# Hidden-layer block quantisation in the feed-forward tiles: exponent and magic-number computation divided between the vector and scalar engines, with a fused scale-and-add for rounding

A Trainium2 kernel in raw Bass, reviewed for correctness before it was run.

## The reference

~~~python
import numpy as np
import jax
import jax.numpy as jnp
def _softmax(x, axis=-1):
    return jax.nn.softmax(x, axis=axis)
def _gelu(x):
    return jax.nn.gelu(x, approximate=True)
def _silu(x):
    return jax.nn.silu(x)
def _sigmoid(x):
    return jax.nn.sigmoid(x)
def _layernorm(x, axis=-1, eps=1e-05):
    m = jnp.mean(x, axis=axis, keepdims=True)
    v = jnp.var(x, axis=axis, keepdims=True)
    return (x - m) / jnp.sqrt(v + eps)
def _scatter_add(tgt, idx, src, axis=0):
    return tgt.at[idx].add(src)
def _segment_sum(src, seg, n):
    return jax.ops.segment_sum(src, seg, n)
kernel_name = 'mk_xattn_ffn_d1_seqx_r4_0b0915'
def setup_inputs(seed: int=0):
    np.random.seed(seed)
    _w = jnp.asarray
    def _rec_inputs():
        import jax
        import jax.numpy as jnp
        _rk = jax.random.key(seed)
        x = -0.0002928 + 1 * jax.random.normal(jax.random.fold_in(_rk, 1), (16, 128, 256), jnp.float32)
        _lenS = 128 - jax.random.randint(jax.random.fold_in(_rk, 7), (16,), 0, max(1, 128 // 4) + 1, jnp.int32)
        _lenS2 = 128 - jax.random.randint(jax.random.fold_in(_rk, 8), (16,), 0, max(1, 128 // 4) + 1, jnp.int32)
        _ctx_1024P = jax.random.normal(jax.random.fold_in(_rk, 11), (16, 16, 256), jnp.float32)
        _ctx_1024c = jax.random.dirichlet(jax.random.fold_in(_rk, 511), 0.3 * jnp.ones((16,), jnp.float32), (16, 128))
        _ctx_1024t = jnp.einsum('bsk,bkd->bsd', _ctx_1024c, _ctx_1024P)
        _ctx_1024t = _ctx_1024t * jax.lax.rsqrt(jnp.mean(jnp.square(_ctx_1024t)) + 1e-12) * 0.953939
        ctx_1024 = -1.39393e-06 + 0.999914 * (_ctx_1024t + 0.3 * jax.random.normal(jax.random.fold_in(_rk, 611), (16, 128, 256), jnp.float32))
        return (x, ctx_1024)
    x, ctx_1024 = _rec_inputs()
    def _L0_xattn_setup():
        import jax, jax.numpy as jnp
        import numpy as np
        N_HEADS = 16
        EMBED = 256
        HEAD_DIM = EMBED // N_HEADS
        key = jax.random.key(seed)
        ks = jax.random.split(key, 11)
        B, S, E = (2, 512, EMBED)
        s = 1.0 / np.sqrt(E)
        return {'q': jax.random.normal(ks[0], (B, S, E), jnp.float32), 'k': jax.random.normal(ks[1], (B, S, E), jnp.float32), 'v': jax.random.normal(ks[2], (B, S, E), jnp.float32), 'Wq': jax.random.normal(ks[3], (E, E), jnp.float32) * s, 'bq': jax.random.normal(ks[4], (E,), jnp.float32) * s, 'Wk': jax.random.normal(ks[5], (E, E), jnp.float32) * s, 'bk': jax.random.normal(ks[6], (E,), jnp.float32) * s, 'Wv': jax.random.normal(ks[7], (E, E), jnp.float32) * s, 'bv': jax.random.normal(ks[8], (E,), jnp.float32) * s, 'Wp': jax.random.normal(ks[9], (E, E), jnp.float32) * s, 'bp': jax.random.normal(ks[10], (E,), jnp.float32) * s}
    _L0_xattn_all = _L0_xattn_setup()
    _L0_xattn_in = {k: v for k, v in _L0_xattn_all.items() if k in ('Wq', 'bq', 'Wk', 'bk', 'Wv', 'bv', 'Wp', 'bp')}
    del _L0_xattn_all
    def _L0_ffn_setup():
        import jax, jax.numpy as jnp
        import numpy as np
        B, S, N_EMBD = (4, 1024, 256)
        HIDDEN = 4 * N_EMBD
        M_BITS_FC = 3
        M_BITS_PROJ = 3
        BLOCK_K = 32
        def block_quant(v, m_bits, bk):
            *lead, K = v.shape
            vb = v.reshape(*lead, K // bk, bk)
            amax = jnp.max(jnp.abs(vb), axis=-1, keepdims=True)
            tiny = jnp.asarray(2.0 ** (-126), v.dtype)
            e = jnp.floor(jnp.log2(jnp.maximum(amax, tiny)))
            scale = jnp.exp2(e - m_bits)
            q = jnp.round(vb / scale) * scale
            q = vb + jax.lax.stop_gradient(q - vb)
            return q.reshape(v.shape)
        def lowprec_linear(x, w, b, m_bits, bk):
            xq = block_quant(x, m_bits, bk)
            wq = block_quant(w, m_bits, bk)
            return jnp.einsum('bsk,nk->bsn', xq, wq) + b
        key = jax.random.key(seed)
        k0, k1, k2 = jax.random.split(key, 3)
        x = jax.random.normal(k0, (B, S, N_EMBD), jnp.float32)
        w_fc = jax.random.normal(k1, (HIDDEN, N_EMBD), jnp.float32) * (1.0 / np.sqrt(N_EMBD))
        b_fc = jnp.zeros((HIDDEN,), jnp.float32)
        w_proj = jax.random.normal(k2, (N_EMBD, HIDDEN), jnp.float32) * (1.0 / np.sqrt(HIDDEN))
        b_proj = jnp.zeros((N_EMBD,), jnp.float32)
        return {'x': x, 'w_fc': w_fc, 'b_fc': b_fc, 'w_proj': w_proj, 'b_proj': b_proj}
    _L0_ffn_all = _L0_ffn_setup()
    _L0_ffn_in = {k: v for k, v in _L0_ffn_all.items() if k in ('w_fc', 'b_fc', 'w_proj', 'b_proj')}
    del _L0_ffn_all
    return {'x': x, 'ctx_1024': ctx_1024, 'L0_xattn_Wq': _L0_xattn_in['Wq'], 'L0_xattn_bq': _L0_xattn_in['bq'], 'L0_xattn_Wk': _L0_xattn_in['Wk'], 'L0_xattn_bk': _L0_xattn_in['bk'], 'L0_xattn_Wv': _L0_xattn_in['Wv'], 'L0_xattn_bv': _L0_xattn_in['bv'], 'L0_xattn_Wp': _L0_xattn_in['Wp'], 'L0_xattn_bp': _L0_xattn_in['bp'], 'L0_ffn_w_fc': _L0_ffn_in['w_fc'], 'L0_ffn_b_fc': _L0_ffn_in['b_fc'], 'L0_ffn_w_proj': _L0_ffn_in['w_proj'], 'L0_ffn_b_proj': _L0_ffn_in['b_proj']}
def reference(x, ctx_1024, L0_xattn_Wq, L0_xattn_bq, L0_xattn_Wk, L0_xattn_bk, L0_xattn_Wv, L0_xattn_bv, L0_xattn_Wp, L0_xattn_bp, L0_ffn_w_fc, L0_ffn_b_fc, L0_ffn_w_proj, L0_ffn_b_proj):
    import jax
    import jax.numpy as jnp
    def _L0_xattn_ref(q, k, v, Wq, bq, Wk, bk, Wv, bv, Wp, bp):
        import jax, jax.numpy as jnp
        import numpy as np
        N_HEADS = 16
        EMBED = 256
        HEAD_DIM = EMBED // N_HEADS
        B, Sq, E = q.shape
        Skv = k.shape[1]
        qh = q @ Wq.T + bq
        kh = k @ Wk.T + bk
        vh = v @ Wv.T + bv
        qh = qh.reshape(B, N_HEADS, Sq, HEAD_DIM)
        kh = kh.reshape(B, N_HEADS, Skv, HEAD_DIM)
        vh = vh.reshape(B, N_HEADS, Skv, HEAD_DIM)
        scale = 1.0 / jnp.sqrt(jnp.float32(HEAD_DIM))
        scores = jnp.einsum('bhqd,bhkd->bhqk', qh, kh) * scale
        causal = jnp.triu(jnp.ones((Sq, Sq), bool), k=1)
        scores = jnp.where(causal, -jnp.inf, scores)
        attn = jax.nn.softmax(scores, axis=-1)
        out = jnp.einsum('bhqk,bhkd->bhqd', attn, vh)
        out = out.reshape(B, Sq, E)
        return out @ Wp.T + bp
    def _L0_ffn_ref(x, w_fc, b_fc, w_proj, b_proj):
        import jax, jax.numpy as jnp
        import numpy as np
        B, S, N_EMBD = (4, 1024, 256)
        HIDDEN = 4 * N_EMBD
        M_BITS_FC = 3
        M_BITS_PROJ = 3
        BLOCK_K = 32
        def block_quant(v, m_bits, bk):
            *lead, K = v.shape
            vb = v.reshape(*lead, K // bk, bk)
            amax = jnp.max(jnp.abs(vb), axis=-1, keepdims=True)
            tiny = jnp.asarray(2.0 ** (-126), v.dtype)
            e = jnp.floor(jnp.log2(jnp.maximum(amax, tiny)))
            scale = jnp.exp2(e - m_bits)
            q = jnp.round(vb / scale) * scale
            q = vb + jax.lax.stop_gradient(q - vb)
            return q.reshape(v.shape)
        def lowprec_linear(x, w, b, m_bits, bk):
            xq = block_quant(x, m_bits, bk)
            wq = block_quant(w, m_bits, bk)
            return jnp.einsum('bsk,nk->bsn', xq, wq) + b
        h = lowprec_linear(x, w_fc, b_fc, M_BITS_FC, BLOCK_K)
        h = jax.nn.gelu(h, approximate=False)
        return lowprec_linear(h, w_proj, b_proj, M_BITS_PROJ, BLOCK_K)
    x = x + _L0_xattn_ref(_layernorm(x, axis=-1), ctx_1024, ctx_1024, L0_xattn_Wq, L0_xattn_bq, L0_xattn_Wk, L0_xattn_bk, L0_xattn_Wv, L0_xattn_bv, L0_xattn_Wp, L0_xattn_bp)
    x = x + _L0_ffn_ref(_layernorm(x, axis=-1), L0_ffn_w_fc, L0_ffn_b_fc, L0_ffn_w_proj, L0_ffn_b_proj)
    return x
_drawn_inputs = setup_inputs
def setup_inputs(seed=0):
    import zlib
    import numpy as np
    out = dict(_drawn_inputs(seed))
    spreads = {'L0_ffn_b_fc': (0.0, 0.1), 'L0_ffn_b_proj': (0.0, 0.1)}
    factors = {}
    for name, (base, spread) in spreads.items():
        noise = np.random.default_rng([zlib.crc32(name.encode()), seed]).standard_normal(out[name].shape)
        drawn = base * np.exp(spread * noise) if base else spread * noise
        out[name] = jnp.asarray(drawn.astype(out[name].dtype))
    for name, factor in factors.items():
        out[name] = (out[name] * factor).astype(out[name].dtype)
    return out
~~~

## The kernel before

This version passed the check below.

Parts that the change does not touch are left out, as marked.

~~~python
from contextlib import ExitStack
import concourse.bass as bass
from concourse import mybir
B, S, E = 16, 128, 256
NH, HD = 16, 16
HID, BLK, MBITS = 1024, 32, 3
P = 128
RPH = S // NH
NJ = E // HD
NPAIR = B // 2
PT = 2 * S
KC = E // P
EPS = 1e-5
BIG = 1e30
SCALE = HD ** -0.5
TINY = 2.0 ** -126
MAGIC = 1.5 * 2.0 ** (23 - MBITS)
NG, NM = 4, 4
NW = 4
def build_program(nc, x, ctx, Wq, bq, Wk, bk, Wv, bv, Wp, bp, w_fc, b_fc, w_proj, b_proj, out):
    f32, bf16, i32 = mybir.dt.float32, mybir.dt.bfloat16, mybir.dt.int32
    ALU, ACT, AX = mybir.AluOpType, mybir.ActivationFunctionType, mybir.AxisListType
    x_v = x.rearrange("b s e -> s b e")
    ctx_v = ctx.rearrange("b s e -> s b e")
    out_v = out.rearrange("b s e -> s b e")
    es = ExitStack()
    with es:
        def sb(name, shape, dt=f32):
            return es.enter_context(nc.sbuf_tensor(name, shape, dt))
        def sem(name):
            return es.enter_context(nc.semaphore(name))
        ident_f = sb("ident_f", [P, P])
        ident_b = sb("ident_b", [P, P], bf16)
        ones_b = sb("ones_b", [65, P], bf16)
        mask_q = sb("mask_q", [P, 2, P], bf16)
        col_i = sb("col_i", [P, P], i32)
        col_f = sb("col_f", [P, P])
        colt_i = sb("colt_i", [P, P], i32)
        colt_f = sb("colt_f", [P, P])
        row_i = sb("row_i", [P, 1], i32)
        row_lo = sb("row_lo", [P, 1], i32)
        row_hi = sb("row_hi", [P, 1], i32)
        row_f = sb("row_f", [P, 1])
        rlo_f = sb("rlo_f", [P, 1])
        rhi_f = sb("rhi_f", [P, 1])
# ... lines 46 to 52 left out
        BP, BF, BO, BN = 0, E, E + HID, 2 * E + HID
# ... lines 54 to 56 left out
        bpart = sb("bpart", [65, BN], bf16)
        fc_rows = sb("fc_rows", [P, HID // P, E])
        pj_rows = sb("pj_rows", [P, KC, HID])
        fc_q = sb("fc_q", [P, HID // P, E], bf16)
        pj_q = sb("pj_q", [P, KC, HID], bf16)
        wfcT = sb("wfcT", [P, KC, HID], bf16)
        wpjT = sb("wpjT", [P, HID // P, E], bf16)
        w_amax = sb("w_amax", [P, HID * KC // BLK // 4])
        w_exp = sb("w_exp", [P, HID * KC // BLK // 4])
        w_mag = [sb(f"w_mag{n}", [P, HID * KC // BLK]) for n in range(2)]
        X = sb("X", [P, B, E])
        XQ = sb("XQ", [P, B, E], bf16)
# ... lines 69 to 77 left out
        QS = [sb(f"QS{n}", [P, NJ // KC * P]) for n in range(2)]
        KS = [sb(f"KS{n}", [P, NJ // KC * P]) for n in range(2)]
        QC = [sb(f"QC{n}", [P, 2 * NM, P]) for n in range(2)]
        VS = [sb(f"VS{n}", [P, NJ // KC * P // 2]) for n in range(2)]
# ... lines 82 to 84 left out
        V1 = [sb(f"V1{n}", [P, NM, NG, 2, 2 * HD]) for n in range(2)]
        negm = sb("negm", [P, 4, 2, 2])
        prob = sb("prob", [P, 4, 2, 2, P])
        probT = sb("probT", [P, 4, 2, 2, P])
        oT = sb("oT", [P, NJ, 2, 4, RPH])
        oden = [sb(f"oden{n}", [P, NG, KC, 2, P // NG]) for n in range(2)]
        lden = sb("lden", [P, KC * 2 * P])
        rden = sb("rden", [P, KC * 2 * P])
        den1 = sb("den1", [P, 2 * PT // NG // NM])
        rden1 = sb("rden1", [P, 2 * PT // NG // NM])
        off1 = lden
        off2 = sb("off2", [P, KC * 2 * P])
        nout = sb("nout", [P, KC * 2 * P])
        onrm = sb("onrm", [P, KC, 2, P])
        st2 = sb("st2", [P, 2, 6])
        mv2 = sb("mv2", [P, 2, 2])
        ve2 = sb("ve2", [P, 2])
        rs2 = sb("rs2", [P, 2])
        xn2 = sb("xn2", [P, 2, E])
        xr2 = sb("xr2", [P, 2, E])
        x_amax = sb("x_amax", [P, 2 * E // BLK])
        x_exp = sb("x_exp", [P, 2 * E // BLK])
        x_mag = sb("x_mag", [P, 2 * E // BLK])
        xqT = [sb(f"xqT{n}", [P, KC, P], bf16) for n in range(2)]
        hrn = [sb(f"hrn{n}", [P, HID]) for n in range(2)]
        hq = [sb(f"hq{n}", [P, HID], bf16) for n in range(2)]
        h_amax = sb("h_amax", [P, HID // BLK])
        h_exp = sb("h_exp", [P, HID // BLK])
        h_mag = [sb(f"h_mag{n}", [P, HID // BLK]) for n in range(2)]
        hqT = [sb(f"hqT{n}", [P, HID // P, P], bf16) for n in range(2)]
        res = [m[:, 0:E] for m in full[0:2]]
        s_banks = es.enter_context(nc.psum_tensor("s_banks", [P, NG, 512], f32))
        bank = [s_banks[:, n, :] for n in range(NG)]
        bank += [es.enter_context(nc.psum_tensor(f"bank{n}", [P, 512], f32)) for n in range(4, 8)]
        t_bank, work0, work1, out_b = bank[4:8]
        down_b, exp_b = bank[6], bank[7]
        names = """x0_in x1_in x_in c0_in c1_in wq_in wk_in wv_in wp_in bias_in brow_in fc_in pj_in
            iota v1_set qs_set warm perm_set row_cast col_cast row_bits wT_in wT_out wp_permuted b_parts b_moved ones_set
            bpart_set bn1 ag1 eps1 pow1 xn_ready tx_done tx_copied tc_done tc_copied
            proj_done proj_copied q_stacked k_stacked v_stacked q_apart bias_scaled
            s_done max_done exp_done pt_done pt_copied av_done v_done v_copied
            o_copied o_moved den_moved rden_out rden_moved lden_done rden_done newton onrm_done y_done y_copied
            bn2 ag2 eps2 pow2 xn2_done amax2 exp2 mag2 round2 xq_done
            w_amax_done w_exp_done w_mag_done w_round fc_ready wtr_done wtr_copied
            tq_done tq_copied f1_done gelu_done h_amax_done h_exp_done h_mag_done h_round hq_done
            th_done th_copied f2_done f2_copied res_done last_res stored0 stored1""".split()
        sm = {n: sem(n) for n in names}
        def quant_exp(eng, dst, src):
            return eng.tensor_scalar(dst.bitcast(i32), src.bitcast(i32), 0x7F800000, None, ALU.bitwise_and)
        def quant_mag(eng, dst, src):
            return eng.tensor_scalar(dst, src, TINY, MAGIC, ALU.max, ALU.mult)
        LAST_OUT = 5
        def hid_b(par):
            return s_banks[:, 2 * par:2 * par + 2, :]
        def apart():
            nc.vector.memset(tick[:, :], 0.0)
        def blocks(ap):
            return ap.rearrange("p (k b) -> p k b", b=BLK)
        def spread(ap, n):
            return ap.unsqueeze(2).to_broadcast([P, n, BLK])
        def v_heads(m):
            return slice(m, m + NM * (P - 1) + 1, NM)
        def y_bank(p):
            return out_b if p == NPAIR - 1 else work1 if p > NPAIR - 4 else work0
        def c_bank(p):
            return out_b if p == 0 else work1
        def x_bank(p):
            return t_bank if p == 0 else work1
        def proj_bank(p, t):
            return work0 if p else (work0, work1, out_b)[t]
        def half_bank(n):
            return bank[5 - n]
        def weight_bank(n):
            return work1 if n == 1 else work0
        def q_bank(t):
            return work0[:, t * P:(t + 1) * P] if t < 2 else t_bank[:, 0:P]
        def pt_bank(k):
            return t_bank
        block = es.enter_context(nc.Block())
        scratch = nc.dram_tensor("rden_scratch", (NG * 8 * P,), f32, kind="Internal").ap()
        def steps(eng, step):
            for i in range(NPAIR):
                step(i, i % 2, i == 0, i == NPAIR - 1)
        def ahead(i):
            return type(i) is not int or i < NPAIR - 2
        def tiles(eng, tile):
            for t in range(B):
                tile(t, t % 2, t == 0, t == B - 1)
        @block.sync
        def _(sp):
# ... lines 175 to 183 left out
            sp.dma_start(wp_rows[:, :, :], Wp.rearrange("(a p) e -> p a e", p=P)).then_inc(sm["wp_in"], 16)
            for bb, at, w in ((bp, BP, E), (b_fc, BF, HID), (b_proj, BO, E)):
                sp.dma_start(b_rows[at // P:(at + w) // P, :], bb.rearrange("(r n) -> r n", n=P)).then_inc(sm["brow_in"], 16)
            def stack_rows(p, par, t):
# ... lines 188 to 212 left out
            def move_out(p):
                sp.wait_ge(sm["o_copied"], 2 * p + 2)
                if p:
                    sp.wait_ge(sm["onrm_done"], p)
# ... lines 217 to 222 left out
            def move_last():
                sp.wait_ge(sm["o_copied"], 2 * NPAIR)
                sp.wait_ge(sm["onrm_done"], NPAIR - 1)
                for g in range(NG):
# ... lines 227 to 272 left out
        def _(act):
# ... lines 274 to 333 left out
            copy_tc(1)
            def exps(k):
                act.wait_ge(sm["max_done"], k + 1)
                if k >= 4:
# ... lines 338 to 344 left out
            def invert(p):
# ... lines 346 to 350 left out
                act.wait_ge(sm["lden_done"], p + 1)
                nc.scalar.activation(rden[:, :], lden[:, :], ACT.Exp, scale=-1.0).then_inc(sm["rden_done"], 1)
            def copy_tq(t, par):
                act.wait_ge(sm["tq_done"], t + 1)
# ... lines 355 to 360 left out
            def copy_weights(n):
                act.wait_ge(sm["wtr_done"], n + 1)
                dst = wfcT if n < 2 else wpjT
                d = dst[:, :, :].rearrange("p a e -> p (a e)")[:, (n % 2) * HID:(n % 2 + 1) * HID]
                nc.scalar.copy(d, weight_bank(n)[:, :].bitcast(bf16)).then_inc(sm["wtr_copied"], 1)
            def copy_out(i, b):
# ... lines 367 to 369 left out
                nc.scalar.copy(oT[:, :, b, :, :],
                               out_b[:, :].rearrange("p (k j r) -> p j k r", j=NJ, r=RPH))\
                    .then_inc(sm["o_copied"], 1)
            def step(i, par, first, last):
                k = 2 * NW * i
                exps(k)
                exps(k + 1)
                if not last:
                    copy_tx(i + 1)
                    copy_proj(i + 1, 0)
                else:
                    copy_weights(0)
                    copy_weights(1)
                if not first:
                    copy_out(i - 1, 1)
                exps(k + 2)
                exps(k + 3)
                copy_v(i, par)
                if not last:
                    copy_proj(i + 1, 1)
                else:
                    copy_weights(2)
                exps(k + 4)
                exps(k + 5)
                if not last:
                    copy_proj(i + 1, 2)
                else:
                    copy_weights(3)
                    invert(i - 1)
                exps(k + 6)
                exps(k + 7)
                copy_out(i, 0)
                if ahead(i):
                    copy_tc(i + 2)
                if not first and not last:
                    invert(i - 1)
                if last:
                    copy_tq(0, 0)
                    copy_tq(1, 1)
            steps(act, step)
            nc.scalar.preload_act_table_set("gelu_and_others")
            def gelu(t, par):
                for n in range(2):
                    act.wait_ge(sm["f1_done"], 2 * t + n + 1)
                    nc.scalar.activation(bank[2 * par + n][:, :], bank[2 * par + n][:, :],
                                         ACT.Gelu).then_inc(sm["gelu_done"], 1)
            gelu(0, 0)
            copy_out(NPAIR - 1, 1)
            def copy_th(t, par):
                act.wait_ge(sm["th_done"], t + 1)
                if t >= 2:
                    act.wait_ge(sm["f2_done"], t - 1)
                nc.scalar.copy(hqT[par][:, :, :].rearrange("p a t -> p (a t)"),
                               bank[5][:, :].bitcast(bf16)).then_inc(sm["th_copied"], 1)
            def tile(t, par, first, last):
                if not last:
                    gelu(t + 1, 1 - par)
                if t < B - 2:
                    copy_tq(t + 2, par)
                if t >= 2:
                    copy_rows(t - 2, par)
                if not first:
                    copy_th(t - 1, 1 - par)
            def copy_rows(t, par):
                act.wait_ge(sm["f2_done"], t + 1)
                if t >= 2:
                    act.wait_ge(sm[f"stored{par}"], 8 * (t - par))
                nc.scalar.copy(res[par], down_b[:, 0:E]).then_inc(sm["f2_copied"], 1)
            tiles(act, tile)
            for n in range(2):
                act.wait_ge(sm["th_done"], B + n)
                if n == 0:
                    act.wait_ge(sm["f2_done"], B - 2)
                nc.scalar.copy(hqT[1][:, 4 * n:4 * n + 4, :].rearrange("p a t -> p (a t)"),
                               half_bank(n)[:, 0:2 * P].bitcast(bf16)).then_inc(sm["th_copied"], 1)
        @block.gpsimd
        def _(pool):
            nc.gpsimd.iota(col_i[:, :], pattern=[[1, P]], base=0, channel_multiplier=0).then_inc(sm["iota"], 1)
            nc.gpsimd.iota(colt_i[:, :], pattern=[[1, NJ], [NJ, RPH]], base=0, channel_multiplier=0).then_inc(sm["iota"], 1)
            nc.gpsimd.iota(row_i[:, :], pattern=[[0, 1]], base=0, channel_multiplier=1).then_inc(sm["iota"], 1)
            nc.gpsimd.memset(neg_half[:, :], -0.5).then_inc(sm["ones_set"], 1)
            nc.gpsimd.memset(ones_b[:, :], 1.0).then_inc(sm["ones_set"], 1)
            def power1(p):
                pool.wait_ge(sm["eps1"], p + 1)
                nc.gpsimd.tensor_tensor(rs1[:, :], ve1[:, :], neg_half[:, :], ALU.pow).then_inc(sm["pow1"], 1)
            def power2(p):
                pool.wait_ge(sm["eps2"], p + 1)
                nc.gpsimd.tensor_tensor(rs2[:, :], ve2[:, :], neg_half[:, :], ALU.pow).then_inc(sm["pow2"], 1)
            def round_rows(p):
                pool.wait_ge(sm["round2"], p + 1)
                nc.gpsimd.tensor_tensor(XQ[:, bass.ds(2 * p, 2), :].rearrange("p b (k c) -> p (b k) c", c=BLK),
                                        blocks(xr2[:, :, :].rearrange("p b e -> p (b e)")),
                                        spread(x_mag[:, :], 2 * E // BLK), ALU.subtract).then_inc(sm["xq_done"], 1)
            pool.wait_ge(sm["ones_set"], 1)
            power1(0)
            pool.wait_ge(sm["xn_ready"], 2)
            for n in range(2):
                nc.gpsimd.memset(QS[n][:, :], 0.0).then_inc(sm["qs_set"], 1)
# ... lines 468 to 471 left out
            def queries_apart(p, par):
                pool.wait_ge(sm["q_stacked"], 16 * NG * (p + 1))
                if p > 1:
                    pool.wait_ge(sm["s_done"], NW * (p - 1))
                nc.gpsimd.tensor_copy(QC[par][:, :, :].rearrange("p n (j w) -> p n j w", j=NJ // KC),
                                      QS[par][:, :].rearrange("p (j n w) -> p n j w", j=NJ // KC, n=2 * NM))\
# ... lines 478 to 481 left out
            def by_token(ap):
                return ap.rearrange("p (n g t) -> p g n t", g=NG, n=2 * KC)
            def normalise(p):
                pool.wait_ge(sm["rden_done"], p + 1)
                nc.gpsimd.tensor_tensor(by_token(off1[:, :]), by_group[1], by_group[2], ALU.mult)\
                    .then_inc(sm["newton"], 1)
                nc.gpsimd.tensor_tensor(by_token(nout[:, :]), by_group[0], by_group[2], ALU.mult)\
                    .then_inc(sm["newton"], 1)
                pool.wait_ge(sm["newton"], 3 * p + 1)
                nc.gpsimd.tensor_scalar(off2[:, :], off1[:, :], -1.0, 2.0, ALU.mult, ALU.add)\
                    .then_inc(sm["newton"], 1)
                pool.wait_ge(sm["newton"], 3 * p + 3)
                if p:
                    pool.wait_ge(sm["y_done"], p)
                nc.gpsimd.tensor_tensor(onrm[:, :, :, :].rearrange("p c b t -> p (c b t)"), off2[:, :],
                                        nout[:, :], ALU.mult).then_inc(sm["onrm_done"], 1)
            def step(i, par, first, last):
                if i > 1:
# ... lines 500 to 512 left out
                if not last:
                    queries_apart(i + 1, 1 - par)
                else:
                    normalise(i - 1)
                    power2(i - 2)
            def round_weights(u):
                n, q = divmod(u, 4)
                rows, dst = ((fc_rows, fc_q), (pj_rows, pj_q))[n]
                nb = HID * KC // BLK // 4
                some = slice(q * nb * BLK, (q + 1) * nb * BLK)
                flat = blocks(rows[:, :, :].rearrange("p a e -> p (a e)")[:, some])
                mag = spread(w_mag[n][:, q * nb:(q + 1) * nb], nb)
                pool.wait_ge(sm["w_mag_done"], u + 1)
                nc.gpsimd.tensor_tensor(flat, flat, mag, ALU.add).then_inc(sm["w_round"], 1)
                pool.wait_ge(sm["w_round"], u + 1)
                nc.gpsimd.tensor_tensor(blocks(dst[:, :, :].rearrange("p a e -> p (a e)")[:, some]), flat, mag,
                                        ALU.subtract).then_inc(sm["fc_ready"], 1)
            steps(pool, step)
            def tile(t, par, first, last):
                if t == 1:
                    round_rows(NPAIR - 3)
                if t == 3:
                    power2(NPAIR - 2)
                if t == 4:
                    round_rows(NPAIR - 2)
                if t == LAST_OUT + 1:
                    power2(NPAIR - 1)
                if t == LAST_OUT + 3:
                    round_rows(NPAIR - 1)
                parts = 2 if last else 1
                for n in range(parts):
                    pool.wait_ge(sm["h_round"], 2 * t + 2 if not last else 2 * t + 1 + n)
                    if t >= 2:
                        pool.wait_ge(sm["th_done"], t - 1)
                    some = slice(n * HID // parts, (n + 1) * HID // parts)
                    nb = HID // BLK // parts
                    nc.gpsimd.tensor_tensor(blocks(hq[par][:, some]), blocks(hrn[par][:, some]),
                                            spread(h_mag[par][:, n * nb:(n + 1) * nb], nb), ALU.subtract)\
                        .then_inc(sm["hq_done"], 1)
                if t >= 2:
                    add_res(t - 2, par)
            def add_res(t, par):
                pool.wait_ge(sm["f2_copied"], t + 1)
                nc.gpsimd.tensor_tensor(res[par], res[par], X[:, bass.ds(t, 1), :].rearrange("p o e -> p (o e)"),
                                        ALU.add).then_inc(sm["res_done"], 1)
            tiles(pool, tile)
        @block.vector
        def _(dve):
            V = nc.vector
            dve.wait_ge(sm["iota"], 3)
            V.tensor_copy(col_f[:, :], col_i[:, :]).then_inc(sm["col_cast"], 1)
            V.tensor_copy(colt_f[:, :], colt_i[:, :]).then_inc(sm["col_cast"], 1)
            V.tensor_copy(row_f[:, :], row_i[:, :]).then_inc(sm["row_cast"], 1)
            V.tensor_scalar(row_lo[:, :], row_i[:, :], RPH - 1, 4, ALU.bitwise_and,
                            ALU.logical_shift_left).then_inc(sm["row_bits"], 1)
            V.tensor_scalar(row_hi[:, :], row_i[:, :], 3, None, ALU.logical_shift_right).then_inc(sm["row_bits"], 1)
            dve.wait_ge(sm["row_bits"], 2)
            V.tensor_copy(rlo_f[:, :], row_lo[:, :]).then_inc(sm["row_cast"], 1)
            V.tensor_copy(rhi_f[:, :], row_hi[:, :]).then_inc(sm["row_cast"], 1)
            dve.wait_ge(sm["row_cast"], 3)
            V.tensor_tensor(rowt_f[:, :], rlo_f[:, :], rhi_f[:, :], ALU.add).then_inc(sm["row_cast"], 1)
            dve.wait_ge(sm["col_cast"], 2)
            V.tensor_scalar(ident_f[:, :], col_f[:, :], row_f[:, :], None, ALU.is_equal).then_inc(sm["perm_set"], 1)
            def stats1(p):
                if type(p) is int and p == 0:
                    dve.wait_ge(sm["x0_in"], 16)
                elif type(p) is int and p == 1:
                    dve.wait_ge(sm["x1_in"], 16)
                else:
                    dve.wait_ge(sm["x_in"], 16)
                for b in range(2):
# ... lines 584 to 589 left out
                dve.wait_ge(sm["ag1"], 2 * p + 2)
                V.tensor_scalar(ve1[:, :], mv1[:, :, 1], EPS, None, ALU.add).then_inc(sm["eps1"], 1)
            def norm1(p):
                dve.wait_ge(sm["pow1"], p + 1)
                if type(p) is not int or p:
                    dve.wait_ge(sm["tx_done"], p)
                for b in range(2):
                    V.tensor_scalar(xn[:, b, :], X[:, bass.ds(2 * p + b, 1), :].rearrange("p o e -> p (o e)"),
                                    mv1[:, b, 0:1], rs1[:, b:b + 1], ALU.subtract, ALU.mult)\
                        .then_inc(sm["xn_ready"], 1)
            stats1(0)
# ... lines 601 to 603 left out
            for g in range(2):
                V.tensor_scalar(mask_q[:, g, :], colt_f[:, :], rowt_f[:, :], -BIG, ALU.is_gt, ALU.mult)\
                    .then_inc(sm["ones_set"], 1)
            dve.wait_ge(sm["bias_in"], 16 * 6)
            V.tensor_scalar(bias_q[:, :], bias[:, 1, :], SCALE, None, ALU.mult).then_inc(sm["bias_scaled"], 1)
            stats1(1)
            norm1(1)
# ... lines 611 to 622 left out
            dve.wait_ge(sm["wT_in"], 4)
            V.tensor_copy(wpT[:, :, :].rearrange("p c f -> p (c f)"), bank[3][:, :]).then_inc(sm["wT_out"], 1)
            dve.wait_ge(sm["q_stacked"], 16 * NG)
            V.tensor_copy(QC[0][:, :, :].rearrange("p n (j w) -> p n j w", j=NJ // KC),
# ... lines 627 to 641 left out
            def by_token(ap):
                return ap.rearrange("p (n g t) -> p g n t", g=NG, n=2 * KC)
            def invert_last():
                dve.wait_ge(sm["den_moved"], 16 * NG)
                V.reciprocal(rden1[:, :], den1[:, :]).then_inc(sm["newton"], 1)
            def normalise_last():
# ... lines 648 to 650 left out
                V.tensor_tensor(by_token(onrm[:, :, :, :].rearrange("p c b t -> p (c b t)")), by_group[0],
                                by_group[2], ALU.mult).then_inc(sm["onrm_done"], 1)
            def residual(p):
                dve.wait_ge(sm["y_done"], p + 1)
                xp = X[:, bass.ds(2 * p, 2), :].rearrange("p b e -> p (b e)")
                V.tensor_tensor(xp, y_bank(p)[:, :], xp, ALU.add).then_inc(sm["y_copied"], 1)
            def stats2(p):
                dve.wait_ge(sm["y_copied"], p + 1)
# ... lines 659 to 666 left out
                dve.wait_ge(sm["ag2"], 2 * p + 2)
                V.tensor_scalar(ve2[:, :], mv2[:, :, 1], EPS, None, ALU.add).then_inc(sm["eps2"], 1)
            def quantise(p):
                dve.wait_ge(sm["pow2"], p + 1)
                for b in range(2):
                    V.tensor_scalar(xn2[:, b, :], X[:, bass.ds(2 * p + b, 1), :].rearrange("p o e -> p (o e)"),
                                    mv2[:, b, 0:1], rs2[:, b:b + 1], ALU.subtract, ALU.mult)\
                        .then_inc(sm["xn2_done"], 1)
                dve.wait_ge(sm["xn2_done"], 2 * p + 2)
                flat = xn2[:, :, :].rearrange("p b e -> p (b e)")
                V.tensor_reduce(x_amax[:, :], blocks(flat), axis=AX.X, op=ALU.max,
                                apply_absolute_value=True).then_inc(sm["amax2"], 1)
            def quantise_rest(p):
                flat = xn2[:, :, :].rearrange("p b e -> p (b e)")
                dve.wait_ge(sm["amax2"], p + 1)
                quant_exp(V, x_exp[:, :], x_amax[:, :]).then_inc(sm["exp2"], 1)
                dve.wait_ge(sm["exp2"], p + 1)
                if type(p) is not int or p:
                    dve.wait_ge(sm["xq_done"], p)
                quant_mag(V, x_mag[:, :], x_exp[:, :]).then_inc(sm["mag2"], 1)
                dve.wait_ge(sm["mag2"], p + 1)
                V.tensor_tensor(blocks(xr2[:, :, :].rearrange("p b e -> p (b e)")), blocks(flat),
                                spread(x_mag[:, :], 2 * E // BLK), ALU.add).then_inc(sm["round2"], 1)
            def weight_part(u):
                n, q = divmod(u, 4)
                nb = HID * KC // BLK // 4
                rows = (fc_rows, pj_rows)[n][:, :, :].rearrange("p a e -> p (a e)")
                return n, rows[:, q * nb * BLK:(q + 1) * nb * BLK], w_mag[n][:, q * nb:(q + 1) * nb], nb
            def weight_exponents(u):
                n, flat, mag, nb = weight_part(u)
                dve.wait_ge(sm[("fc_in", "pj_in")[n]], 16)
                V.tensor_reduce(w_amax[:, :], blocks(flat), axis=AX.X, op=ALU.max,
                                apply_absolute_value=True).then_inc(sm["w_amax_done"], 1)
                dve.wait_ge(sm["w_amax_done"], u + 1)
                quant_exp(V, w_exp[:, :], w_amax[:, :]).then_inc(sm["w_exp_done"], 1)
                dve.wait_ge(sm["w_exp_done"], u + 1)
                quant_mag(V, mag, w_exp[:, :]).then_inc(sm["w_mag_done"], 1)
            EXPONENTS_AT = {(0, 3): 0, (1, 0): 1, (1, 1): 2, (1, 3): 3, (2, 1): 4, (2, 3): 5, (3, 3): 6, (4, 3): 7}
            def weights_at(i, w):
# ... lines 706 to 729 left out
                maxes(k + 5)
                copy_pt(k + 3)
                if i > 2:
                    quantise_rest(i - 3)
                if ahead(i):
                    stats1(i + 2)
                weights_at(i, 2)
                if last:
                    residual(i - 2)
                maxes(k + 6)
                copy_pt(k + 4)
                maxes(k + 7)
                copy_pt(k + 5)
                if ahead(i):
                    norm1(i + 2)
                weights_at(i, 3)
                if last:
                    stats2(i - 2)
            steps(dve, step)
            copy_pt(2 * NW * NPAIR - 2)
            quantise(NPAIR - 3)
            copy_pt(2 * NW * NPAIR - 1)
            def tile(t, par, first, last):
                if t == LAST_OUT + 1:
                    residual(NPAIR - 1)
                    stats2(NPAIR - 1)
                dve.wait_ge(sm["gelu_done"], 2 * t + 2)
                V.tensor_reduce(h_amax[:, :].rearrange("p (n k) -> p n k", n=2),
                                hid_b(par).rearrange("p n (k b) -> p n k b", b=BLK), axis=AX.X, op=ALU.max,
                                apply_absolute_value=True).then_inc(sm["h_amax_done"], 1)
                dve.wait_ge(sm["h_amax_done"], t + 1)
                if t == 1:
                    dve.wait_ge(sm["o_copied"], 2 * NPAIR)
                exps = h_exp[:, :] if t in (0, LAST_OUT) else exp_b[:, 0:HID // BLK]
                quant_exp(V, exps, h_amax[:, :]).then_inc(sm["h_exp_done"], 1)
                dve.wait_ge(sm["h_exp_done"], t + 1)
                if t >= 2:
                    dve.wait_ge(sm["hq_done"], t - 1)
                quant_mag(V, h_mag[par][:, :], exps).then_inc(sm["h_mag_done"], 1)
                if t == 0:
                    quantise_rest(NPAIR - 3)
                if t == 2:
                    residual(NPAIR - 2)
                if t in (3, LAST_OUT + 2):
                    quantise(NPAIR - 2 + t // LAST_OUT)
                    quantise_rest(NPAIR - 2 + t // LAST_OUT)
                dve.wait_ge(sm["h_mag_done"], t + 1)
                for n in range(2):
                    V.tensor_tensor(blocks(hrn[par][:, 512 * n:512 * n + 512]), blocks(bank[2 * par + n][:, :]),
                                    spread(h_mag[par][:, 512 // BLK * n:512 // BLK * (n + 1)], 512 // BLK), ALU.add)\
                        .then_inc(sm["h_round"], 1)
                if t == 2:
                    stats2(NPAIR - 2)
                if t == LAST_OUT - 1:
                    normalise_last()
                if t == 1:
                    invert_last()
            tiles(dve, tile)
            for t in range(B - 2, B):
                par = t % 2
                dve.wait_ge(sm["f2_done"], t + 1)
                dve.wait_ge(sm[f"stored{par}"], 8 * (t - par))
                V.tensor_tensor(res[par], down_b[:, 0:E], X[:, bass.ds(t, 1), :].rearrange("p o e -> p (o e)"),
                                ALU.add).then_inc(sm["last_res"], 1)
        @block.tensor
        def _(pe):
            T = nc.tensor
            def by_rows(to, k, b):
                return to[:, k * PT:(k + 1) * PT].rearrange("p (g b w) -> p g b w", g=NG, b=2)[:, :, b]
            def trans_x(p):
                pe.wait_ge(sm["xn_ready"], 2 * p + 2)
                if p:
                    pe.wait_ge(sm["tc_copied"], p + 1)
                for b in range(2):
                    for k in range(KC):
                        ins = T.transpose(by_rows(x_bank(p), k, b), xn[:, b, P * k:P * k + P], ident_f[:, :])
                ins.then_inc(sm["tx_done"], 1)
# ... lines 807 to 816 left out
            def project(p, t):
# ... lines 818 to 821 left out
                if t == 0 and p > 3:
                    pe.wait_ge(sm["y_copied"], p - 3)
                src = xnT if t == 1 else cT
                for c in range(KC):
                    for k in range(KC):
                        ins = T.matmul(proj_bank(p, t)[:, c * PT:(c + 1) * PT], wT[:, t, k, c, :], src[:, k, :],
                                       start=(k == 0), stop=(k == KC - 1))
                ins.then_inc(sm["proj_done"], 1)
            def trans_w(n):
                pe.wait_ge(sm[("wk_in", "wq_in", "wv_in")[n]], 32)
                for k in range(KC):
                    for c in range(KC):
                        ins = T.transpose(bank[n][:, (KC * k + c) * P:(KC * k + c + 1) * P],
                                          w_rows[:, n, c, P * k:P * k + P], ident_f[:, :])
                ins.then_inc(sm["wT_in"], 1)
            pe.wait_ge(sm["ones_set"], 2)
            def keep_busy(to, count):
                for n in range(count):
                    ins = T.matmul(to[:, 0:P], ones_b[:, :], ones_b[:, :], start=True, stop=True)
                ins.then_inc(sm["warm"], 1)
            keep_busy(bank[3], 40)
            pe.wait_ge(sm["perm_set"], 1)
            trans_c(0, 0)
            trans_w(0)
            keep_busy(bank[3], 6)
            trans_w(1)
            trans_x(0)
# ... lines 849 to 855 left out
            for c in range(KC):
                for a in range(KC):
                    ins = T.transpose(bank[3][:, (KC * c + a) * P:(KC * c + a + 1) * P],
                                      wp_perm[:, a, c, :], ident_f[:, :])
            ins.then_inc(sm["wT_in"], 1)
            trans_c(1, 1)
            keep_busy(bank[0], 40)
            def scores(i, w, par):
                if w == 0:
# ... lines 865 to 880 left out
            def transpose_probs(k):
                pe.wait_ge(sm["exp_done"], k + 1)
                if k:
                    pe.wait_ge(sm["pt_copied"], k if pt_bank(k) is t_bank else k - 1)
                for u in range(2):
                    for s in range(2):
# ... lines 887 to 898 left out
            def attend(i, w):
# ... lines 900 to 902 left out
                if w % 2 == 0 and (w or i):
                    pe.wait_ge(sm["o_copied"], 2 * i + w // 2)
                for s in range(2):
                    b, m = divmod(2 * w + s, NM)
# ... lines 907 to 910 left out
            def project_out(p):
# ... lines 912 to 918 left out
                else:
                    pe.wait_ge(sm["o_copied"], 2 * NPAIR)
                for b in range(2):
                    o = y_bank(p)[:, b * E:(b + 1) * E]
# ... lines 923 to 1031 left out
            def trans_h(t, par):
                pe.wait_ge(sm["hq_done"], t + 1)
                if t == 0:
                    pe.wait_ge(sm["tq_copied"], 2)
# ... lines 1036 to 1066 left out
            def half_of_last(n):
                pe.wait_ge(sm["hq_done"], B + n)
                if n == 0:
                    pe.wait_ge(sm["th_copied"], B - 1)
# ... lines 1071 to 1084 left out
_INS = ['x', 'ctx_1024', 'L0_xattn_Wq', 'L0_xattn_bq', 'L0_xattn_Wk', 'L0_xattn_bk', 'L0_xattn_Wv', 'L0_xattn_bv',
        'L0_xattn_Wp', 'L0_xattn_bp', 'L0_ffn_w_fc', 'L0_ffn_b_fc', 'L0_ffn_w_proj', 'L0_ffn_b_proj']
def kernel(**inputs):
# ... lines 1088 to 1093 left out
    for name in _INS:
        a = np.ascontiguousarray(inputs[name])
        arrays[f"in_{name}"] = a
        args.append(nc.dram_tensor(f"in_{name}", a.shape, mb.dt.from_np(a.dtype), kind="ExternalInput").ap())
    args.append(nc.dram_tensor("out_0", (B, S, E), mb.dt.float32, kind="ExternalOutput").ap())
# ... lines 1099 to 1102 left out
~~~

## The change

The change shortens the vector engine's chain in each feed-forward tile. One two-op bit instruction turns the block maximum into 1.5·2^e. A `scalar_tensor_tensor` then multiplies that by 2^20 and adds the GELU output, so rounding no longer waits for a separate magnitude instruction. The scalar engine builds the same magnitude in `h_mag` for the subtraction on GpSimd. The block maxima take over the spare PSUM space that held the exponents, and the exponents move to two SBUF buffers.

~~~diff
--- before.py
+++ after.py
@@ -14,8 +14,9 @@
 BIG = 1e30
 SCALE = HD ** -0.5
 TINY = 2.0 ** -126
 MAGIC = 1.5 * 2.0 ** (23 - MBITS)
+RAISE = 2.0 ** (23 - MBITS)
 NG, NM = 4, 4
 NW = 4
 def build_program(nc, x, ctx, Wq, bq, Wk, bk, Wv, bv, Wp, bp, w_fc, b_fc, w_proj, b_proj, out):
     f32, bf16, i32 = mybir.dt.float32, mybir.dt.bfloat16, mybir.dt.int32
@@ -108,9 +109,9 @@
         xqT = [sb(f"xqT{n}", [P, KC, P], bf16) for n in range(2)]
         hrn = [sb(f"hrn{n}", [P, HID]) for n in range(2)]
         hq = [sb(f"hq{n}", [P, HID], bf16) for n in range(2)]
         h_amax = sb("h_amax", [P, HID // BLK])
-        h_exp = sb("h_exp", [P, HID // BLK])
+        h_exp = [sb(f"h_exp{n}", [P, HID // BLK]) for n in range(2)]
         h_mag = [sb(f"h_mag{n}", [P, HID // BLK]) for n in range(2)]
         hqT = [sb(f"hqT{n}", [P, HID // P, P], bf16) for n in range(2)]
         res = [m[:, 0:E] for m in full[0:2]]
         s_banks = es.enter_context(nc.psum_tensor("s_banks", [P, NG, 512], f32))
@@ -130,8 +131,11 @@
             th_done th_copied f2_done f2_copied res_done last_res stored0 stored1""".split()
         sm = {n: sem(n) for n in names}
         def quant_exp(eng, dst, src):
             return eng.tensor_scalar(dst.bitcast(i32), src.bitcast(i32), 0x7F800000, None, ALU.bitwise_and)
+        def half_up(eng, dst, src):
+            return eng.tensor_scalar(dst.bitcast(i32), src.bitcast(i32), 0x7F800000, 0x00400000, ALU.bitwise_and,
+                                     ALU.bitwise_or)
         def quant_mag(eng, dst, src):
             return eng.tensor_scalar(dst, src, TINY, MAGIC, ALU.max, ALU.mult)
         LAST_OUT = 5
         def hid_b(par):
@@ -139,8 +143,12 @@
         def apart():
             nc.vector.memset(tick[:, :], 0.0)
         def blocks(ap):
             return ap.rearrange("p (k b) -> p k b", b=BLK)
+        def h_exps(t):
+            return h_exp[t % 2][:, :]
+        def h_maxima(t):
+            return h_amax[:, :] if t in (0, LAST_OUT) else exp_b[:, 0:HID // BLK]
         def spread(ap, n):
             return ap.unsqueeze(2).to_broadcast([P, n, BLK])
         def v_heads(m):
             return slice(m, m + NM * (P - 1) + 1, NM)
@@ -425,12 +433,18 @@
                 if not last:
                     gelu(t + 1, 1 - par)
                 if t < B - 2:
                     copy_tq(t + 2, par)
+                magic(t, par)
                 if t >= 2:
                     copy_rows(t - 2, par)
                 if not first:
                     copy_th(t - 1, 1 - par)
+            def magic(t, par):
+                act.wait_ge(sm["h_exp_done"], t + 1)
+                if t >= 2:
+                    act.wait_ge(sm["hq_done"], t - 1)
+                nc.scalar.activation(h_mag[par][:, :], h_exps(t), ACT.Copy, scale=RAISE).then_inc(sm["h_mag_done"], 1)
             def copy_rows(t, par):
                 act.wait_ge(sm["f2_done"], t + 1)
                 if t >= 2:
                     act.wait_ge(sm[f"stored{par}"], 8 * (t - par))
@@ -541,8 +555,9 @@
                     round_rows(NPAIR - 1)
                 parts = 2 if last else 1
                 for n in range(parts):
                     pool.wait_ge(sm["h_round"], 2 * t + 2 if not last else 2 * t + 1 + n)
+                    pool.wait_ge(sm["h_mag_done"], t + 1)
                     if t >= 2:
                         pool.wait_ge(sm["th_done"], t - 1)
                     some = slice(n * HID // parts, (n + 1) * HID // parts)
                     nb = HID // BLK // parts
@@ -753,31 +768,32 @@
                 if t == LAST_OUT + 1:
                     residual(NPAIR - 1)
                     stats2(NPAIR - 1)
                 dve.wait_ge(sm["gelu_done"], 2 * t + 2)
-                V.tensor_reduce(h_amax[:, :].rearrange("p (n k) -> p n k", n=2),
+                if t == 1:
+                    dve.wait_ge(sm["o_copied"], 2 * NPAIR)
+                V.tensor_reduce(h_maxima(t).rearrange("p (n k) -> p n k", n=2),
                                 hid_b(par).rearrange("p n (k b) -> p n k b", b=BLK), axis=AX.X, op=ALU.max,
                                 apply_absolute_value=True).then_inc(sm["h_amax_done"], 1)
                 dve.wait_ge(sm["h_amax_done"], t + 1)
-                if t == 1:
-                    dve.wait_ge(sm["o_copied"], 2 * NPAIR)
-                exps = h_exp[:, :] if t in (0, LAST_OUT) else exp_b[:, 0:HID // BLK]
-                quant_exp(V, exps, h_amax[:, :]).then_inc(sm["h_exp_done"], 1)
-                dve.wait_ge(sm["h_exp_done"], t + 1)
+                exps = h_exps(t)
                 if t >= 2:
-                    dve.wait_ge(sm["hq_done"], t - 1)
-                quant_mag(V, h_mag[par][:, :], exps).then_inc(sm["h_mag_done"], 1)
+                    dve.wait_ge(sm["h_mag_done"], t - 1)
+                half_up(V, exps, h_maxima(t)).then_inc(sm["h_exp_done"], 1)
                 if t == 0:
                     quantise_rest(NPAIR - 3)
                 if t == 2:
                     residual(NPAIR - 2)
                 if t in (3, LAST_OUT + 2):
                     quantise(NPAIR - 2 + t // LAST_OUT)
                     quantise_rest(NPAIR - 2 + t // LAST_OUT)
-                dve.wait_ge(sm["h_mag_done"], t + 1)
+                dve.wait_ge(sm["h_exp_done"], t + 1)
+                if t >= 2:
+                    dve.wait_ge(sm["hq_done"], t - 1)
                 for n in range(2):
-                    V.tensor_tensor(blocks(hrn[par][:, 512 * n:512 * n + 512]), blocks(bank[2 * par + n][:, :]),
-                                    spread(h_mag[par][:, 512 // BLK * n:512 // BLK * (n + 1)], 512 // BLK), ALU.add)\
+                    V.scalar_tensor_tensor(blocks(hrn[par][:, 512 * n:512 * n + 512]),
+                                           spread(exps[:, 512 // BLK * n:512 // BLK * (n + 1)], 512 // BLK), RAISE,
+                                           blocks(bank[2 * par + n][:, :]), ALU.mult, ALU.add)\
                         .then_inc(sm["h_round"], 1)
                 if t == 2:
                     stats2(NPAIR - 2)
                 if t == LAST_OUT - 1:
~~~

## The check

The check is the build for the chip, then a run in the instruction-level simulator with its race detector on. The run must end, and the outputs must be finite and agree with the reference within bounds. The ways it can end:

A. it passes
B. a data race: two accesses to the same memory (SBUF, PSUM or DRAM) that nothing orders, a PSUM bank conflict among them
C. a semaphore race: a wait that different increments can meet, or an increment or clear that is not ordered with a wait and can change what the wait sees
D. deadlock or hang: instructions wait on each other for ever, whether the build finds the cycle, the simulator stops, or the run times out
E. NaN or inf turns up in an output or on the way
F. wrong values: finite, but they differ from the reference by more than the check allows
G. a read of memory that was never written or still holds another tile's data, or an access out of bounds
H. the build refuses the kernel: no space, an operand or instruction that the hardware rules do not allow, or a check of the builder such as low-precision accumulation
I. the chip stops the program with an error

## The review, before the run

**Numerics.** `half_up` gives (amax & 0x7F800000) | 0x00400000, which is 1.5·2^e. Multiplied by `RAISE` = 2^20 it equals the old `MAGIC`·2^e exactly. The fp32 spacing there is 2^(e-3), so the add still rounds half to even at the reference's step. ACT's Copy with a power-of-two scale gives the identical number, so GpSimd subtracts what DVE added. The `TINY` clamp is gone, but a zero maximum now yields 2^-127, which is harmless.

**Operand rules.** `scalar_tensor_tensor` has `exps` in SBUF and only `bank[2 * par + n]` in PSUM. This respects the one-PSUM-input limit of the Trainium skill's PSUM page. The reduce writes fp32 to PSUM, which is allowed. Two integer ops in one `tensor_scalar` already occur in `row_lo`. GpSimd reads only SBUF.

**`h_exp[par]`.** `half_up(t)` writes it. The STT and `magic(t)` read it, both behind `h_exp_done >= t+1`. Reuse after `magic(t-2)` is covered by `h_mag_done >= t-1`. The STT of t-2 is earlier on the same engine, and DVE's `h_amax_done >= t+1` wait on the later reduce covers it.

**`h_mag[par]`.** ACT writes it after `hq_done >= t-1`, so GpSimd tiles 0..t-2 are finished. GpSimd reads it after `h_mag_done >= t+1`. `magic` runs in all 16 tiles, once each, and is now the only incrementer. The last tile's two halves both wait for 16.

**`hrn[par]`.** The `hq_done >= t-1` wait moved down but still precedes the STT writes. GpSimd still waits for `h_round`.

**`exp_b` (bank 7, also `out_b`).**
- Tile 1: `o_copied >= 16` now precedes the reduce, the first write there.
- Tiles 0 and 5 use `h_amax`.
- Tile 4: DVE waits for `h_exp_done >= 5` before the STT and `normalise_last`. The last projection reads `onrm`, so its bank-7 write comes after that read.
- Tile 6: `residual(7)` reads the bank, and `stats2(7)` waits on `y_copied` before the reduce overwrites it.
- Tile to tile: `half_up(t-1)` has been waited for before the next reduce.

**Deadlock.** GpSimd tile t now needs `magic(t)`, which on ACT follows `gelu(t+1)` and `copy_tq(t+2)`. A cycle would need PE to issue `trans_h(t)` before f1(t+1) or the transpose for t+2. `trans_h` fills all of bank 5 every tile, so for t ≥ 1 it must already wait for `copy_th(t-1)`. That copy already followed `gelu(t+1)` and `copy_tq(t+2)` in the passing version, so PE must already issue both first. Tile 0 follows the same loop body on ACT, and likely the same order on PE.

`magic(t)` also delays `copy_rows(t-2)` and `copy_th(t-1)` until DVE reaches `half_up(t)`. In tiles 2, 3 and 7, `residual` or `quantise` comes after `half_up`, so nothing new blocks there. `half_up`'s own wait on `magic(t-2)` is already met, because `gelu(t)` follows that call on ACT.

**Least trusted place: tile 6.** `residual(7)` waits for `y_done >= 8` ahead of `half_up(6)`. ACT therefore holds `copy_th(5)` and `copy_rows(4)` until the last output projection is done. PE must issue that projection before the down-projection of tile 5 and before `trans_h(6)`. Its place on PE is not shown. `onrm` is ready at the end of DVE tile 4, and `LAST_OUT = 5` together with the bank-7 avoidance in tile 5 puts the projection in PE tile 5. The down-projection of tile 5 needs `copy_th(5)`, which is in ACT tile 6. A projection placed later than that would have stalled or deadlocked the old pipeline.

**Space.** One more [128, 32] fp32 buffer costs 128 bytes per partition. The full SBUF total is not visible, but this is small. No semaphore is added.

Chances: A 0.87, B 0.03, C 0.01, D 0.05, E 0.005, F 0.01, G 0.005, H 0.02, I 0.00.

Forecast: A

## The result

The version passed the check. It also gave the right result on a Trainium2 chip.

## An earlier try

An earlier version of this change failed with a data race:

~~~text
RaceCondition: Single-core race (core 0)
WRITE(hrn1) without proper synchronization with prior op READ(hrn1) which is Pool instruction #92, but this WRITE is only synchronized with Pool instructions through #91.
Prior Instruction I-1459 :  PL TensorTensor wait:S[th_done]>=2 out=[dt.bfloat16@hq1_set:[[1024, 128], [1, 1024]]] in=[dt.float32@hrn1_set:[[1024, 128], [1, 1024]], dt.float32@h_mag1_set:[[32, 128], [1, 32], [0, 32]]] op=AluOpType.subtract  update:S[hq_done]++1
Current Instruction I-2264 : DVE TensorScalarPtr wait:S[h_exp_done]>=6 out=[dt.float32@hrn1_set:[[1024, 128], [1, 512]]] in=[dt.float32@h_exp1_set:[[32, 128], [1, 16], [0, 32]], 1048576, dt.float32@s_banks_set+1024:[[2048, 128], [1, 512]]] op0=AluOpType.mult reverse0=False op1=AluOpType.add reverse1=False apply_transpose=False is_tensor_scalar_addr=False is_scalar_tensor_tensor=True is_tensor_tensor_scan=False negate_second_output=False  update:S[h_round]++1
~~~

From that version to this one:

~~~diff
--- before.py
+++ after.py
@@ -138,38 +138,38 @@
         def quant_mag(eng, dst, src):
             return eng.tensor_scalar(dst, src, TINY, MAGIC, ALU.max, ALU.mult)
         LAST_OUT = 5
         def hid_b(par):
             return s_banks[:, 2 * par:2 * par + 2, :]
         def apart():
             nc.vector.memset(tick[:, :], 0.0)
         def blocks(ap):
             return ap.rearrange("p (k b) -> p k b", b=BLK)
+        def h_exps(t):
+            return h_exp[t % 2][:, :]
+        def h_maxima(t):
+            return h_amax[:, :] if t in (0, LAST_OUT) else exp_b[:, 0:HID // BLK]
         def spread(ap, n):
             return ap.unsqueeze(2).to_broadcast([P, n, BLK])
         def v_heads(m):
             return slice(m, m + NM * (P - 1) + 1, NM)
         def y_bank(p):
             return out_b if p == NPAIR - 1 else work1 if p > NPAIR - 4 else work0
         def c_bank(p):
             return out_b if p == 0 else work1
         def x_bank(p):
             return t_bank if p == 0 else work1
         def proj_bank(p, t):
             return work0 if p else (work0, work1, out_b)[t]
         def half_bank(n):
             return bank[5 - n]
         def weight_bank(n):
             return work1 if n == 1 else work0
-        def h_exps(t):
-            return h_exp[t % 2][:, :]
-        def h_maxima(t):
-            return h_amax[:, :] if t in (0, LAST_OUT) else exp_b[:, 0:HID // BLK]
         def q_bank(t):
             return work0[:, t * P:(t + 1) * P] if t < 2 else t_bank[:, 0:P]
         def pt_bank(k):
             return t_bank
         block = es.enter_context(nc.Block())
         scratch = nc.dram_tensor("rden_scratch", (NG * 8 * P,), f32, kind="Internal").ap()
         def steps(eng, step):
             for i in range(NPAIR):
                 step(i, i % 2, i == 0, i == NPAIR - 1)
@@ -781,18 +781,20 @@
                 half_up(V, exps, h_maxima(t)).then_inc(sm["h_exp_done"], 1)
                 if t == 0:
                     quantise_rest(NPAIR - 3)
                 if t == 2:
                     residual(NPAIR - 2)
                 if t in (3, LAST_OUT + 2):
                     quantise(NPAIR - 2 + t // LAST_OUT)
                     quantise_rest(NPAIR - 2 + t // LAST_OUT)
                 dve.wait_ge(sm["h_exp_done"], t + 1)
+                if t >= 2:
+                    dve.wait_ge(sm["hq_done"], t - 1)
                 for n in range(2):
                     V.scalar_tensor_tensor(blocks(hrn[par][:, 512 * n:512 * n + 512]),
                                            spread(exps[:, 512 // BLK * n:512 // BLK * (n + 1)], 512 // BLK), RAISE,
                                            blocks(bank[2 * par + n][:, :]), ALU.mult, ALU.add)\
                         .then_inc(sm["h_round"], 1)
                 if t == 2:
                     stats2(NPAIR - 2)
                 if t == LAST_OUT - 1:
                     normalise_last()
~~~

## Which parts matter

Each of these was run through the same check:

- the change without its part at lines 545 to 757 (from `if t >= 2:`) of the kernel before: failed with a data race ("RaceCondition: Single-core race (core 0) / READ(h_mag0) without proper synchronization with prior op WRITE(h_mag0) which is Activation instruction #397, but this READ is only synchronized with Activation instructions through #392. / Prior Instruction I-1053 : ACT Activation wait:S[h_exp_done]>=1 out=[dt.float32@h_mag0_set:[[32, 128], [1, 32]]] in=[dt.float32@h_exp0_set:[[32, 128], [1, 32]], 0, 1048576, 0] func=ActivationFunctionType.Copy  update:S[h_mag_done]++1")

## Why

**`hrn[par]`: the earlier try decides.** In the kernel before, DVE waited `dve.wait_ge(sm["hq_done"], t - 1)` ahead of `quant_mag`. That one wait covered two buffers: `h_mag[par]`, written next, and `hrn[par]`, written later in the trip. When the `h_mag` write moved to ACT, its wait moved into `magic`, but the `hrn` write stayed on DVE.

The earlier try had no `hq_done` wait before `V.scalar_tensor_tensor` and raced on `hrn1`. The DVE write carries `wait:S[h_exp_done]>=6`, so t + 1 = 6 and t = 5. The GpSimd read carries `wait:S[th_done]>=2`, so t - 1 = 2 and t = 3. These are two trips of the same parity.

The remaining waits reach too far back. `half_up(5)` waits for `magic(3)`, which waits only for `hq_done >= 2`, so tiles 0 and 1. `gelu(5)` follows `copy_th(2)` on ACT. That copy needs `trans_h(2)` and so GpSimd tile 2, one tile short of tile 3. The restored `dve.wait_ge(sm["hq_done"], t - 1)` asks at t = 5 for 4 increments, which are tiles 0 to 3. The other difference between the two versions only moves two helper functions.

No report for tiles 3 and 4 is shown. For these, `quantise(6)` in DVE tile 3 waits for `power2(NPAIR - 2)`, which GpSimd issues after its tile 2. What covered tile 2 lies partly in PE lines left out.

**`h_mag[par]` read: the run with a part left out decides.** Before, `h_round` implied that `h_mag` was written, since DVE wrote it and waited for it. Now `h_round` of a tile follows `half_up` of that tile but not its `magic`. Without the part that includes `pool.wait_ge(sm["h_mag_done"], t + 1)`, the check reported a race on `h_mag0`. The write carries `wait:S[h_exp_done]>=1`, so it is `magic(0)`.

The printed numbers fit the ACT order. If `gelu(0)` is #391 and #392, then `copy_out` is #393, `gelu(1)` is #394 and #395, `copy_tq(2)` is #396 and `magic(0)` is #397. On that count GpSimd knew ACT only through `gelu(0)`.

**`h_mag[par]` rewrite.** `magic` waits `act.wait_ge(sm["hq_done"], t - 1)`, so the reader of tile t - 2 is done. Dropping that wait was not run.

**`h_exp[par]` rewrite.** Both readers of tile t - 2 come before `half_up(t)`. The fused add is earlier on DVE and is covered by the wait `dve.wait_ge(sm["h_amax_done"], t + 1)` on the later reduce, and `magic(t-2)` is covered by `dve.wait_ge(sm["h_mag_done"], t - 1)`. `gelu(t)` also follows `magic(t-2)` on ACT, so that wait may be redundant. This was not run.

**Bank 7.** The maxima now land in `exp_b` one instruction earlier than the exponents did. The `o_copied` wait of tile 1 therefore moved above `V.tensor_reduce`. The left-out part spans that place too, but its printed report concerns `h_mag0` alone, so the need for this move is not shown by a run.

**Numbers.** The old magnitude was 2^e times 1.5·2^20. The new one is 1.5·2^e, from the bit operation, times `RAISE` = 2^20. Both factors are exact, so DVE adds and GpSimd subtracts the same value. The passing run supports this for the drawn inputs. An all-zero block was not shown.

**Not settled.** Much of the PE order, including the place of the last output projection, lies in lines left out. The passing run met no deadlock, but it does not show how much slack there is. No timing is printed.

## On a chip

This version also gave the right result on a Trainium2 chip, so the chip result shown gives no sign of a fault that the simulator had hidden. Bank 7 is still worth care. The PSUM page of the Trainium skill says that two engines meeting in one bank and quadrant raise an error rather than stall, so the ordering around `exp_b` must hold at the chip's own timing, and the number of chip runs is not given.

## The review in hindsight

The forecast was right. Two short lines carried it, and both name waits that another run shows to be needed. On `hrn` the review says: "The `hq_done >= t-1` wait moved down but still precedes the STT writes." The earlier try without that wait raced there. On `h_mag` it says "GpSimd reads it after `h_mag_done >= t+1`", and the run without that part raced there.

The review gave neither line the weight it had. It did not say that one old wait had guarded both `h_mag` and `hrn`. It also did not say that `h_round` had stopped implying a written `h_mag`. Its place of least trust, the last output projection around tile 6, proved harmless. Its argument there had to rest on PE lines that are left out. The subtracted value, the counts and the one-PSUM-input rule were worked out correctly.

## What to carry to other kernels

When a write moves to another engine, list every buffer that its old waits protected. A wait placed before one write may also have guarded a later write that stays behind, as `hq_done` did for `hrn`. Then check each consumer's semaphore again: a signal that once implied two finished writes, as `h_round` did, may imply only one after the split. With two buffers in turn, count how many trips back the remaining waits reach, since one trip short can already be a race.
